# A change to a kernel

A Trainium2 kernel in Tile for eight cores. Each change is traced through the code before it is run; then its result is given, and at the end why.

## The inputs

From the reference program:

~~~python
kernel_name = 'mk_adaln_d1_jaxref_r8_d9799a'
~~~

The reference program's inputs, by name, type and shape, before any split over the cores:

~~~text
L0_attn_x: bfloat16 [8, 512, 128]
L0_attn_Wq: bfloat16 [128, 1024]
L0_attn_Wk: bfloat16 [128, 1024]
L0_attn_Wv: bfloat16 [128, 1024]
L0_attn_Wo: bfloat16 [1024, 128]
L0_attn_rel_emb: bfloat16 [32, 16]
L0_ffn_gate_w: bfloat16 [2, 128]
L0_ffn_w1: bfloat16 [2, 128, 512]
L0_ffn_b1: bfloat16 [2, 512]
L0_ffn_w2: bfloat16 [2, 512, 128]
L0_ffn_b2: bfloat16 [2, 128]
L0_ffn_sw1: bfloat16 [128, 512]
L0_ffn_sb1: bfloat16 [512]
L0_ffn_sw2: bfloat16 [512, 128]
L0_ffn_sb2: bfloat16 [128]
L0_c: bfloat16 [8, 128]
L0_wmod: bfloat16 [128, 768]
~~~

## The kernel

This version passes the check below.

~~~python
import numpy as np
import ml_dtypes
from concourse import mybir
import concourse.bass as bass
from concourse.kernels.custom_comms.mesh import tile_mesh_allgather_device
BF = mybir.dt.bfloat16
HF = mybir.dt.float16
F32 = mybir.dt.float32
AF = mybir.ActivationFunctionType
ALU = mybir.AluOpType
AX = mybir.AxisListType
BUCKET_STARTS = [0, 1, 2, 3, 4, 5, 6, 7, 8, 12, 16, 23, 32, 46, 64, 91]
ALPHA = 3.5
POOL_STEPS = (0, 1, 3, 5, 9, 11, 13)
SHARED_STEPS = (10, 12, 14, 15)
def input_shard_spec():
    b = ("core_a", "core_b", "hbm")
    return {"L0_attn_x": (b, None, None), "L0_c": (b, None)}
def _bucket(d):
    n = -d
    base = 16 if n < 0 else 0
    n = abs(n)
    return base + sum(1 for s in BUCKET_STARTS[1:] if n >= s)
def kernel(tc, ins, outs):
    nc = tc.nc
    x_d, c_d = ins["L0_attn_x"], ins["L0_c"]
    out_d = outs[0]
    groups = [list(range(8))]
    E = mybir.EngineType
    oh = np.zeros((32, 512 + 128), np.float32)
    for i in range(511):
        oh[_bucket(255 - i), i] += 1.0
        oh[15, i] -= 1.0
    oh[31, 512:] += 1.0
    oh[15, 512:] -= 1.0
    oh_d = nc.inline_tensor(oh.astype(ml_dtypes.bfloat16), name="oh_tab")
    eye = np.eye(128, dtype=np.float32)
    rev = np.kron(np.eye(2), np.eye(64)[::-1])
    idh_d = nc.inline_tensor(np.concatenate([eye, rev], 1).astype(np.float16), name="idh_tab")
    idb_d = nc.inline_tensor(eye.astype(ml_dtypes.bfloat16), name="idb_tab")
    with tc.sbuf_pool(name="const", bufs=1) as cp, tc.sbuf_pool(name="work", bufs=2) as wp, \
            tc.psum_pool(name="ps", bufs=1) as ps, tc.manual_schedule(engines={E.PE, E.Activation, E.DVE, E.Pool, E.SP}):
        def mm(out, lhsT, rhs, start, stop, **kw):
            return nc.tensor.matmul(out, lhsT, rhs, start=start, stop=stop, **kw)
        def misc(shape, dtype=F32):
            return ps.tile(shape, dtype, name="m", tag="m", bufs=4)
        def big(shape=(128, 1024), dtype=F32):
            return ps.tile(list(shape), dtype, name="S", tag="S", bufs=2, offset=0)
        def bank(i):
            return ps.tile([128, 2, 256], F32, name=f"B{i}", tag=f"B{i}", bufs=1, offset=2048 * i)
        x = cp.tile([128, 2, 2, 128], BF, name="x")
        ccol = cp.tile([128, 1], BF, name="ccol")
        idhr = cp.tile([128, 256], HF, name="idhr")
        idh = idhr[:, 0:128]
        wmod = cp.tile([128, 6, 128], BF, name="wmod")
        wk = cp.tile([128, 1024], BF, name="wk")
        wq = cp.tile([128, 1024], BF, name="wq")
        wv = cp.tile([128, 1024], BF, name="wv")
        idb = cp.tile([128, 128], BF, name="idb")
        rel = cp.tile([32, 16], BF, name="rel")
        oht = cp.tile([32, 640], BF, name="oht")
        rows = cp.tile([14, 128], BF, name="rows")
        nc.sync.dma_start(out=x[:], in_=x_d[0].rearrange("(h p b) d -> p h b d", p=128, b=2))
        nc.sync.dma_start(out=ccol[:], in_=c_d.rearrange("o d -> d o"))
        nc.gpsimd.dma_start(out=rel[:], in_=ins["L0_attn_rel_emb"][:, :])
        nc.gpsimd.dma_start(out=oht[:], in_=oh_d[:, :])
        wmod_d = ins["L0_wmod"].rearrange("k (s d) -> k s d", s=6)
        nc.sync.dma_start(out=wmod[:, 0:2, :], in_=wmod_d[:, 0:2, :])
        nc.sync.dma_start(out=idhr[:], in_=idh_d[:, :])
        nc.sync.dma_start(out=wk[:], in_=ins["L0_attn_Wk"][:, :])
        nc.sync.dma_start(out=wq[:], in_=ins["L0_attn_Wq"][:, :])
        nc.sync.dma_start(out=wv[:], in_=ins["L0_attn_Wv"][:, :])
        nc.sync.dma_start(out=wmod[:, 2:6, :], in_=wmod_d[:, 2:6, :])
        nc.sync.dma_start(out=idb[:], in_=idb_d[:, :])
        b1z = cp.tile([128, 1536], BF, name="b1z")
        wsrc = cp.tile([128, 512], BF, name="wsrc")
        nc.vector.memset(wsrc[:], 0.0)
        epsc = cp.tile([128, 1], F32, name="epsc")
        nc.vector.memset(epsc[:], 1e-5)
        tiny = cp.tile([128, 1], F32, name="tiny")
        nc.vector.memset(tiny[:], 1e-30)
        nc.scalar.preload_act_table_set("natural_log_exp_and_others")
        ones = cp.tile([128, 128], BF, name="ones")
        nc.gpsimd.memset(ones[:], 1.0)
        v = cp.tile([128, 4, 16, 65], HF, name="v")
        nc.gpsimd.memset(v[:, :, :, 64:65], 1.0)
        nc.gpsimd.memset(b1z[:], 0.0)
        nc.gpsimd.dma_start(out=b1z[0:1, 0:1024], in_=ins["L0_ffn_b1"].rearrange("(o e) h -> o (e h)", o=1))
        nc.gpsimd.dma_start(out=b1z[0:1, 1024:1536], in_=ins["L0_ffn_sb1"].rearrange("(o h) -> o h", o=1))
        nc.gpsimd.dma_start(out=rows[0:8, :], in_=ins["L0_ffn_b1"].rearrange("e (c p) -> (e c) p", p=128))
        nc.gpsimd.dma_start(out=rows[8:12, :], in_=ins["L0_ffn_sb1"].rearrange("(c p) -> c p", p=128))
        nc.gpsimd.dma_start(out=rows[12:14, :], in_=ins["L0_ffn_gate_w"][:, :])
        ones2 = cp.tile([128, 256], BF, name="ones2")
        nc.gpsimd.memset(ones2[:], 1.0)
        wps_ = [big()]
        def warm(n, w=512):
            for _ in range(n):
                mm(wps_[0][:, 0:w], wsrc[:, 0:128], wsrc[:, 0:w], True, True)
        def ln_stats(blocks, tag):
            n = len(blocks)
            st = wp.tile([128, n, 6], F32, name="st" + tag)
            mv = wp.tile([128, n, 2], F32, name="mv" + tag)
            for i, b in enumerate(blocks):
                nc.vector.bn_stats(st[:, i, :], b)
            for i, b in enumerate(blocks):
                nc.vector.bn_aggr(mv[:, i, :], st[:, i, :])
            return mv
        def ln_rstd(mv, n, tag):
            lv = wp.tile([128, n, 1], F32, name="lv" + tag)
            nc.scalar.activation(lv[:], mv[:, :, 1:2], AF.Ln, bias=epsc[:])
            rs = wp.tile([128, n, 1], F32, name="rs" + tag)
            nc.scalar.activation(rs[:], lv[:], AF.Exp, scale=-0.5)
            return rs
        en = cp.tile([128, 1], F32, name="en")
        sg = cp.tile([128, 1], F32, name="sg")
        shl = cp.tile([128, 2], BF, name="shl")
        xn = cp.tile([128, 4, 128], HF, name="xn")
        modc = cp.tile([128, 2], F32, name="modc")
        modd = cp.tile([128, 2], F32, name="modd")
        ca1, sa, cb1, sb = (t[:, j:j + 1] for t in (modc, modd) for j in range(2))
        hT = cp.tile([128, 512], HF, name="hT")
        def xnorm(eng, h, b, mv, rs):
            eng.tensor_scalar(xn[:, 2 * h + b, :], x[:, h, b, :], mv[:, b, 0:1], rs[:, b, :], ALU.subtract, ALU.mult)
        hTr = cp.tile([128, 512], HF, name="hTr")
        hp_ = {}
        def hperm(h, rev):
            t = hp_[h, rev] = misc([128, 2, 128])
            for b in range(2):
                mm(t[:, b ^ rev, :], xn[:, 2 * h + b, :], idhr[:, rev * 128:rev * 128 + 128], True, True)
        def hmod(h, rev):
            dst = (hTr if rev else hT)[:, h * 256:(h + 1) * 256].rearrange("k (p b) -> k b p", b=2)
            if rev:
                nc.scalar.activation(dst, hp_[h, rev][:], AF.Identity, bias=sa, scale=ca1)
            else:
                nc.vector.tensor_scalar(dst, hp_[h, rev][:], ca1, sa, ALU.mult, ALU.add)
        sq = cp.tile([128, 2, 8, 8], F32, name="sq")
        sqr = cp.tile([128, 16], BF, name="sqr")
        def squares(i):
            w = (wk, wq)[i]
            nc.scalar.activation(sq[:, i], w[:].rearrange("k (p s f) -> k p s f", p=8, f=16)[:, :, :, 0], AF.Square)
        def modulation(t_p, sc, sh):
            for j, sl in enumerate((sc, sh)):
                for i in range(2):
                    mm(t_p[:, j:j + 1], wmod[:, sl, :], shl[:, i:i + 1], i == 0, i == 1)
        def modulation_copy(t, t_p):
            nc.vector.tensor_scalar(t[:, 0:1], t_p[:, 0:1], 1.0, None, ALU.add)
            nc.vector.tensor_copy(t[:, 1:2], t_p[:, 1:2])
        K = {}
        warm(6)
        modc_p = misc([128, 2])
        L_p = misc([16, 512])
        ss_p = misc([128, 32])
        nc.scalar.activation(en[:], ccol[:], AF.Exp, scale=-1.0)
        mv0 = ln_stats([x[:, 0, b, :] for b in range(2)], "1")
        nc.vector.tensor_scalar(en[:], en[:], 1.0, None, ALU.add)
        nc.vector.reciprocal(sg[:], en[:])
        nc.vector.tensor_tensor(shl[:, 0:1], sg[:], ccol[:], ALU.mult)
        nc.vector.scalar_tensor_tensor(shl[:, 1:2], ccol[:], sg[:], shl[:, 0:1], ALU.mult, ALU.subtract)
        rs0 = ln_rstd(mv0, 2, "1")
        mm(L_p[:, 0:511], rel[:], oht[:, 0:511], True, True)
        mm(ss_p[:, 16:32], oht[:, 512:640], rel[:], True, True)
        EL = cp.tile([16, 512], BF, name="EL")
        nc.scalar.activation(EL[:, 0:511], L_p[:, 0:511], AF.Exp)
        mv1 = ln_stats([x[:, 1, b, :] for b in range(2)], "1")
        rs1 = ln_rstd(mv1, 2, "1")
        squares(0)
        modulation(modc_p, 1, 0)
        warm(2)
        xnorm(nc.vector, 0, 0, mv0, rs0)
        xnorm(nc.vector, 0, 1, mv0, rs0)
        hperm(0, 1)
        hperm(0, 0)
        modulation_copy(modc, modc_p)
        xnorm(nc.vector, 1, 0, mv1, rs1)
        xnorm(nc.vector, 1, 1, mv1, rs1)
        warm(1)
        hmod(0, 1)
        hperm(1, 1)
        hperm(1, 0)
        hmod(0, 0)
        squares(1)
        hmod(1, 1)
        with nc.allow_low_precision(reason="a scale estimate only"):
            nc.vector.tensor_reduce(sqr[:].rearrange("k (a p) -> k a p", a=2), sq[:], AX.X, ALU.add)
        hmod(1, 0)
        L_dram = nc.dram_tensor("L_dram", [16, 512], BF)
        E_dram = nc.dram_tensor("E_dram", [16, 512], BF)
        TE = [cp.tile([128, 2, 346], BF, name=f"TE{p}") for p in range(8)]
        def load_T(p, src):
            nc.sync.dma_start(out=TE[p][:], in_=bass.AP(src, 2 * p * 512, [[1, 128], [512, 2], [1, 346]]))
        wo = cp.tile([128, 8, 128], BF, name="wo")
        w1 = cp.tile([128, 3, 512], BF, name="w1")
        w2 = cp.tile([128, 12, 128], BF, name="w2")
        b2 = cp.tile([1, 3, 128], BF, name="b2")
        QT = [[None, None] for _ in range(8)]
        KT = [None] * 8
        def proj_k(p, halves=None, pool=misc):
            if KT[p] is None:
                KT[p] = cp.tile([128, 512], HF, name=f"KT{p}")
            for c in (halves or [slice(0, 512)]):
                t = pool([128, 512])
                mm(t[:, c], wk[:, p * 128:(p + 1) * 128], hTr[:, c], True, True)
                nc.vector.tensor_copy(KT[p][:, c], t[:, c])
        def proj_q(p, hf, copy=None, pool=misc):
            t = pool([128, 256])
            mm(t[:], wq[:, p * 128:(p + 1) * 128], hT[:, hf * 256:hf * 256 + 256], True, True)
            QT[p][hf] = cp.tile([128, 256], HF, name=f"QT{p}_{hf}")
            (copy or nc.vector.tensor_copy)(QT[p][hf][:], t[:])
        def proj_v(b, i, copy=None):
            t = misc([128, 512])
            mm(t[:], hTr[:, b * 128:(b + 1) * 128], wv[:, i * 512:(i + 1) * 512], True, True)
            (copy or nc.vector.tensor_copy)(v[:, b, i * 8:(i + 1) * 8, 0:64], t[:].rearrange("k (h d) -> k h d", d=64))
        ed = cp.tile([128, 16, 1], F32, name="ed")
        vp = cp.tile([128, 2, 16, 65], HF, name="vp")
        R = cp.tile([128, 2, 8, 4], F32, name="R")
        nshift = cp.tile([128, 8], F32, name="nshift")
        BAND = [{}, {}]
        for hf in range(2):
            for kb in range(4):
                lo = max(hf * 256, (kb - 1) * 128)
                hi = min(hf * 256 + 256, kb * 128 + 218)
                if hi > lo:
                    BAND[hf][kb] = (lo - hf * 256, lo - kb * 128 + 128, hi - lo)
        ctxn = [cp.tile([128, 2, 1024], HF, name=f"ctxn{h}") for h in range(2)]
        NS = 16
        St, Pt = {}, {}
        def scores(s, j):
            hf, p = divmod(s, 8)
            S = St[s, j] = big()
            for i in range(2):
                kb = 2 * j + i
                for h in range(2):
                    r = slice(64 * h, 64 * h + 64)
                    mm(S[:, h * 512 + i * 256:h * 512 + i * 256 + 256], KT[p][r, kb * 128:(kb + 1) * 128], QT[p][hf][r, :],
                       i == 0, False, tile_position=(64 * h, 0), skip_group_check=True)
        def expo(s, j):
            P = Pt[s, j] = wp.tile([128, 2, 2, 256], BF, name="P", tag="P", bufs=12)
            nc.scalar.activation(P[:].rearrange("k a b q -> k (a b q)"), St.pop((s, j))[:], AF.Exp, bias=nshift[:, s % 8:s % 8 + 1])
        def mult(s, j):
            hf, p = divmod(s, 8)
            for i in range(2):
                if 2 * j + i in BAND[hf]:
                    q0, t0, w = BAND[hf][2 * j + i]
                    eng = nc.gpsimd if s in POOL_STEPS or (s in SHARED_STEPS and 2 * j + i == 3) else nc.vector
                    band = Pt[s, j][:, :, i, q0:q0 + w]
                    eng.tensor_tensor(band, band, TE[p][:, :, t0:t0 + w], ALU.mult)
        def ctx_sum(s, C, kbs, first):
            hf, p = divmod(s, 8)
            for n, kb in enumerate(kbs):
                for qb in range(2):
                    for h in range(2):
                        vt = vp[:, kb - 2] if (kb > 2 * hf + qb + 1) else v[:, kb]
                        mm(C[:, qb * 2 + h, :], Pt[s, kb // 2][:, h, kb % 2, qb * 128:(qb + 1) * 128], vt[:, 2 * p + h, :],
                           first and n == 0 and qb == 0 and h == 0, not first and n == 1, skip_group_check=True)
        def ctx(s):
            hf, p = divmod(s, 8)
            C = misc([128, 4, 65])
            for qb in range(2):
                for h in range(2):
                    for kb in range(4):
                        vt = vp[:, kb - 2] if (kb > 2 * hf + qb + 1) else v[:, kb]
                        mm(C[:, qb * 2 + h, :], Pt[s, kb // 2][:, h, kb % 2, qb * 128:(qb + 1) * 128], vt[:, 2 * p + h, :],
                           kb == 0, kb == 3)
            ctx_norm(s, C)
        def ctx_norm(s, C):
            hf, p = divmod(s, 8)
            del Pt[s, 0], Pt[s, 1]
            nc.vector.reciprocal(R[:, hf, p, :], C[:, :, 64])
            nc.vector.tensor_tensor(
                ctxn[hf][:, :, p * 128:(p + 1) * 128].rearrange("k q (h d) -> k q h d", h=2),
                C[:, :, 0:64].rearrange("k (q h) d -> k q h d", q=2),
                R[:, hf, p, :].rearrange("k (q h o) -> k q h o", q=2, o=1).to_broadcast([128, 2, 2, 64]), ALU.mult)
        def late_a():
            m_p = misc([128, 4])
            modulation(m_p[:, 0:2], 4, 3)
            modulation(m_p[:, 2:4], 2, 5)
            modulation_copy(modd, m_p[:, 0:2])
            lo, g = cp.tile([128, 2], F32, name="lo"), cp.tile([128, 2], F32, name="g")
            nc.vector.tensor_scalar(lo[:], m_p[:, 2:4], -0.25, None, ALU.min)
            nc.vector.scalar_tensor_tensor(g[:], m_p[:, 2:4], 0.25, lo[:], ALU.max, ALU.subtract)
            nc.vector.scalar_tensor_tensor(g[:], m_p[:, 2:4], 0.0, g[:], ALU.is_ge, ALU.mult)
            gh = cp.tile([128, 2, 2], BF, name="gh")
            nc.vector.tensor_tensor(g[:], g[:], lo[:], ALU.add)
            nc.vector.tensor_copy(gh[:, 0, :], g[:])
            nc.vector.tensor_tensor(gh[:, 1, :], g[:], gh[:, 0, :], ALU.subtract)
            gr = K["gr"] = cp.tile([128, 4, 128], BF, name="gr")
            nc.gpsimd.tensor_copy(gr[:], gh[:].rearrange("k t s -> k (t s)").unsqueeze(2).to_broadcast([128, 4, 128]))
            rT_p = misc([128, 14], BF)
            nc.tensor.transpose(rT_p[:], rows[:], idb[0:14, 0:14])
            rT = K["rT"] = cp.tile([128, 14], F32, name="rT")
            nc.vector.tensor_copy(rT[:], rT_p[:])
            ng = cp.tile([128, 1], F32, name="ng")
            g0r = K["g0r"] = cp.tile([128, 2, 128], BF, name="g0r")
            nc.gpsimd.tensor_copy(g0r[:, 0, :], rT[:, 12:13].to_broadcast([128, 128]))
            nc.gpsimd.tensor_scalar(ng[:], rT[:, 13:14], -1.0, None, ALU.mult)
            nc.gpsimd.tensor_copy(g0r[:, 1, :], ng[:].to_broadcast([128, 128]))
        def late_b():
            g_p = misc([128, 2, 128])
            for s in range(2):
                for t in range(2):
                    mm(g_p[:, s, :], K["gr"][:, 2 * t + s, :], idb[:], t == 0, t == 1)
            ga = K["ga"] = cp.tile([128, 256], F32, name="ga")
            nc.vector.tensor_copy(ga[:], g_p[:].rearrange("k a d -> k (a d)"))
        def late_c():
            ga = K["ga"]
            wos = K["wos"] = cp.tile([128, 8, 128], BF, name="wos")
            nc.gpsimd.tensor_tensor(wos[:], wo[:], ga[:, 0:128].unsqueeze(1).to_broadcast([128, 8, 128]), ALU.mult)
        def late_d():
            ga = K["ga"]
            w2s = K["w2s"] = cp.tile([128, 12, 128], BF, name="w2s")
            nc.gpsimd.tensor_tensor(w2s[:], w2[:], ga[:, 128:256].unsqueeze(1).to_broadcast([128, 12, 128]), ALU.mult)
        def late_e():
            bt = misc([128, 128])
            for e in range(3):
                mm(bt[:], ones[0:1, :], b2[:, e, :], e == 0, e == 2)
            b2r = K["b2r"] = cp.tile([128, 128], F32, name="b2r")
            nc.vector.tensor_tensor(b2r[:], bt[:], K["ga"][:, 128:256], ALU.mult)
        ctxT = [cp.tile([128, 8, 256], HF, name=f"ctxT{h}") for h in range(2)]
        W = [{}, {}]
        def tr(hf, p0, n, copy=None, pool=misc):
            tp = pool([128, n, 256], HF)
            for i in range(n):
                for qb in range(2):
                    nc.tensor.transpose(tp[:, i, qb * 128:(qb + 1) * 128],
                                        ctxn[hf][:, qb, (p0 + i) * 128:(p0 + i + 1) * 128], idh[:])
            (copy or nc.vector.tensor_copy)(ctxT[hf][:, p0:p0 + n, :], tp[:])
        def attn_out(hf, pairs=range(8)):
            w = W[hf]
            if 0 in pairs:
                w["o_p"] = misc([128, 2, 128])
            for p in pairs:
                for b in range(2):
                    mm(w["o_p"][:, b, :], ctxT[hf][:, p, b::2], K["wos"][:, p, :], p == 0 and b == 0, False, skip_group_check=True)
        def x1_stats(hf):
            w = W[hf]
            for b in range(2):
                mm(w["o_p"][:, b, :], idb[:], x[:, hf, b, :], False, True, skip_group_check=True)
            st = wp.tile([128, 2, 6], F32, name="st2", tag="st2")
            w["mv"] = wp.tile([128, 2, 2], F32, name="mv2", tag="mv2")
            for b in range(2):
                nc.vector.bn_stats(st[:, b, :], w["o_p"][:, b, :])
            for b in range(2):
                nc.vector.bn_aggr(w["mv"][:, b, :], st[:, b, :])
        def x1_keep(hf):
            w = W[hf]
            x1b = w["x1b"] = wp.tile([128, 258], F32, name="x1b", tag="x1b")
            nc.gpsimd.memset(x1b[:, 256:258], 0.0)
            nc.vector.tensor_tensor(x1b[:, 0:256].rearrange("k (b d) -> k b d", b=2), w["o_p"][:],
                                    K["b2r"][:].unsqueeze(1).to_broadcast([128, 2, 128]), ALU.add)
        def ln2_rstd(hf):
            W[hf]["rs"] = ln_rstd(W[hf]["mv"], 2, "2")
        def ln2_norm(hf):
            w = W[hf]
            w["n2"] = wp.tile([128, 2, 128], HF, name="n2", tag="n2")
            for b in range(2):
                nc.vector.tensor_scalar(w["n2"][:, b, :], w["o_p"][:, b, :], w["mv"][:, b, 0:1], w["rs"][:, b, :], ALU.subtract, ALU.mult)
        def ln2_mod(hf):
            w = W[hf]
            h2_p = misc([128, 256], HF)
            for b in range(2):
                nc.tensor.transpose(h2_p[:, b * 128:(b + 1) * 128], w["n2"][:, b, :], idh[:])
            h2 = w["h2"] = wp.tile([128, 256], HF, name="h2", tag="h2")
            nc.vector.tensor_scalar(h2[:], h2_p[:], cb1, sb, ALU.mult, ALU.add)
            w["hid"] = wp.tile([128, 12, 256], BF, name="hid", tag="hid")
        def gate(hf):
            w = W[hf]
            h2 = w["h2"]
            gd = misc([128, 256])
            for t in range(2):
                mm(gd[:], K["g0r"][:, t, :], h2[:], t == 0, t == 1)
            mk = w["mk"] = wp.tile([128, 2, 256], HF, name="mk", tag="mk")
            nc.vector.scalar_tensor_tensor(mk[:, 0, :], gd[:], 0.0, h2[:], ALU.is_ge, ALU.mult)
            nc.vector.tensor_tensor(mk[:, 1, :], h2[:], mk[:, 0, :], ALU.subtract)
        def hidden(hf, k, hp, eng, later=None):
            w = W[hf]
            e, ch = divmod(k, 4)
            rhs = w["h2"][:] if e == 2 else w["mk"][:, e, :]
            mm(hp, w1[:, e, ch * 128:(ch + 1) * 128], rhs, True, True)
            rT = K["rT"]
            def relu():
                if eng is nc.scalar:
                    nc.scalar.activation(w["hid"][:, k, :], hp, AF.Relu, bias=rT[:, k:k + 1])
                else:
                    nc.vector.tensor_scalar(w["hid"][:, k, :], hp, rT[:, k:k + 1], 0.0, ALU.add, ALU.max)
            if later is None:
                relu()
            else:
                later.append(relu)
        def hidden_bias(t, g):
            for i in range(2):
                k = ORDER[2 * g + i]
                mm(t[:, i, :], b1z[:, k * 128:(k + 1) * 128], ones2[:], i == 0, False, skip_group_check=True)
        def hidden_sum(hf, t, g):
            w = W[hf]
            for i in range(2):
                e, ch = divmod(ORDER[2 * g + i], 4)
                rhs = w["h2"][:] if e == 2 else w["mk"][:, e, :]
                mm(t[:, i, :], w1[:, e, ch * 128:(ch + 1) * 128], rhs, False, True, skip_group_check=True)
        def hidden_relu(hf, t, g, eng):
            k = ORDER[2 * g]
            o = W[hf]["hid"][:, k:k + 2, :]
            if eng is nc.scalar:
                nc.scalar.activation(o, t[:], AF.Relu)
            else:
                nc.vector.tensor_scalar(o, t[:], 0.0, None, ALU.max)
        ORDER = [8, 9, 10, 11, 0, 1, 2, 3, 4, 5, 6, 7]
        def down(hf, ks=range(12), pool=misc):
            w = W[hf]
            if 0 in ks:
                w["f_p"] = pool([128, 2, 128])
            for n in ks:
                for b in range(2):
                    mm(w["f_p"][:, b, :], w["hid"][:, ORDER[n], b * 128:(b + 1) * 128], K["w2s"][:, ORDER[n], :],
                       n == 0 and b == 0, n == 11, skip_group_check=True)
        def finish(hf):
            w = W[hf]
            w["fin"] = wp.tile([128, 258], BF, name="fin", tag="fin")
            nc.vector.tensor_tensor(w["fin"][:, 0:256], w["f_p"][:].rearrange("k b d -> k (b d)"), w["x1b"][:, 0:256], ALU.add)
            nc.gpsimd.tensor_copy(w["fin"][:, 256:258], ones[:, 0:2])
        def send(hf):
            n = 2 if hf else 1
            m = 128 // n
            pieces = [wp.tile([m, 8, 258], BF, name=f"every{n}{i}") for i in range(n)]
            with tc.collective(replica_groups=groups, shared_outs=[t[:] for t in pieces], sems=n) as cc:
                incs = [cc.remote_dma_broadcast_einops(t[:], W[hf]["fin"][i * m:(i + 1) * m, :], remote_sem=cc.sems[i], repeat="R p f -> S p R f")
                        for i, t in enumerate(pieces)]
                for i, t in enumerate(pieces):
                    cc.wait_inc(cc.sems[i], incs[i], acquire=[t[:]])
            for i, t in enumerate(pieces):
                t0 = hf * 256 + i * 2 * m
                nc.sync.dma_start(out=out_d[:, t0:t0 + 2 * m, :].rearrange("r (p b) d -> p r (b d)", b=2), in_=t[:, :, 0:256])
            return pieces[0]
        def check_rows():
            mx = wp.tile([128, 2], F32, name="mx")
            nc.vector.tensor_reduce(mx[:, 0:1], R[:], AX.XYZ, ALU.max)
            nc.vector.tensor_reduce(mx[:, 1:2], R[:], AX.XYZ, ALU.min)
            bad = wp.tile([128, 2], BF, name="bad")
            nc.gpsimd.tensor_scalar(bad[:, 0:1], mx[:, 0:1], 1e30, None, ALU.is_gt)
            nc.gpsimd.tensor_scalar(bad[:, 1:2], mx[:, 1:2], 1e-30, None, ALU.is_lt)
            K["bad"] = bad
        def exact_attention():
            l_p = misc([16, 512])
            mm(l_p[:, 0:511], rel[:], oht[:, 0:511], True, True)
            L = wp.tile([16, 512], BF, name="L")
            nc.vector.tensor_copy(L[:, 0:511], l_p[:, 0:511])
            nc.sync.dma_start(out=L_dram[:, 0:511], in_=L[:, 0:511])
            for p in range(8):
                load_T(p, L_dram)
            d_p = misc([128, 16])
            mm(d_p[:], oht[:, 512:640], rel[:], True, True)
            dl = wp.tile([128, 16], F32, name="dl")
            nc.vector.tensor_copy(dl[:], d_p[:])
            for h in range(16):
                p, r = h // 2, slice(64 * (h % 2), 64 * (h % 2) + 64)
                for q in range(4):
                    hf, qb = divmod(q, 2)
                    S = misc([128, 512])
                    band = [kb for kb in range(4) if abs(kb - q) <= 1]
                    mm(S[:], QT[p][hf][r, qb * 128:(qb + 1) * 128], KT[p][r, :], True, False, tile_position=(64 * (h % 2), 0), skip_group_check=True)
                    for kb in band:
                        t0 = (q - kb) * 128 + 128
                        w = min(128, 346 - t0)
                        mm(S[0:w, kb * 128:(kb + 1) * 128], TE[p][:, h % 2, t0:t0 + w], idb[:], False, kb == band[-1], skip_group_check=True)
                    sb = wp.tile([128, 512], F32, name="xs", tag="xs")
                    far = min(512, (q + 2) * 128)
                    nc.vector.tensor_copy(sb[:, 0:far], S[:, 0:far])
                    if far < 512:
                        nc.vector.tensor_scalar(sb[:, far:512], S[:, far:512], dl[:, h:h + 1], None, ALU.add)
                    m = wp.tile([128, 3], F32, name="xm", tag="xm")
                    nc.vector.tensor_reduce(m[:, 0:1], sb[:], AX.X, ALU.max)
                    nc.vector.tensor_scalar(m[:, 1:2], m[:, 0:1], -1.0, None, ALU.mult)
                    Pq = wp.tile([128, 512], HF, name="xp", tag="xp")
                    nc.scalar.activation(Pq[:], sb[:], AF.Exp, bias=m[:, 1:2])
                    Pt_p = misc([128, 4, 128], HF)
                    for kb in range(4):
                        nc.tensor.transpose(Pt_p[:, kb, :], Pq[:, kb * 128:(kb + 1) * 128], idh[:])
                    Pk = wp.tile([128, 4, 128], HF, name="xk", tag="xk")
                    nc.vector.tensor_copy(Pk[:], Pt_p[:])
                    C = misc([128, 65])
                    for kb in range(4):
                        mm(C[:], Pk[:, kb, :], v[:, kb, h, :], kb == 0, kb == 3)
                    nc.vector.reciprocal(m[:, 2:3], C[:, 64:65])
                    nc.vector.tensor_scalar(ctxn[hf][:, qb, h * 64:(h + 1) * 64], C[:, 0:64], m[:, 2:3], None, ALU.mult)
        def fallback(every):
            cnt = wp.tile([1, 1], F32, name="cnt")
            nc.vector.tensor_reduce(cnt[:], every[0:1, :, 256:258], AX.XYZ, ALU.add)
            cnti = wp.tile([1, 1], mybir.dt.int32, name="cnti")
            nc.vector.tensor_copy(cnti[:], cnt[:])
            rv = nc.values_load(cnti[:], min_val=0, max_val=4096)
            with tc.If(rv > 0):
                exact_attention()
                for hf in range(2):
                    tr(hf, 0, 4)
                    tr(hf, 4, 4)
                    attn_out(hf)
                    x1_stats(hf)
                    x1_keep(hf)
                    ln2_rstd(hf)
                    ln2_norm(hf)
                    ln2_mod(hf)
                    gate(hf)
                    for k in range(12):
                        hp = misc([128, 256])
                        hidden(hf, k, hp[:], nc.vector)
                    down(hf)
                    finish(hf)
                    send(hf)
        proj_k(0, [slice(0, 256)])
        proj_q(0, 0, nc.scalar.copy)
        mm(ss_p[:, 0:16], ones[:], sqr[:], True, True)
        prod = cp.tile([128, 8], F32, name="prod")
        nc.vector.tensor_copy(prod[:], ss_p[:, 0:8])
        nc.vector.tensor_tensor(prod[:], prod[:], ss_p[:, 8:16], ALU.mult)
        proj_k(0, [slice(256, 512)])
        nc.scalar.activation(prod[:], prod[:], AF.Ln, bias=tiny[:])
        nc.scalar.activation(prod[:], prod[:], AF.Exp, scale=0.5)
        nc.scalar.mul(nshift[:], prod[:], -ALPHA)
        scores(0, 0)
        scores(0, 1)
        expo(0, 0)
        nc.scalar.activation(ed[:, :, 0], ss_p[:, 16:32], AF.Exp)
        proj_q(1, 0)
        proj_k(1)
        proj_v(0, 0)
        nc.sync.dma_start(out=E_dram[:, 0:511], in_=EL[:, 0:511])
        load_T(0, E_dram)
        load_T(1, E_dram)
        for p in range(2, 8):
            load_T(p, E_dram)
        nc.sync.dma_start(out=wo[:], in_=ins["L0_attn_Wo"].rearrange("(c p) d -> p c d", p=128))
        nc.sync.dma_start(out=w1[:, 0:2, :], in_=ins["L0_ffn_w1"].rearrange("e d h -> d e h"))
        nc.sync.dma_start(out=w1[:, 2, :], in_=ins["L0_ffn_sw1"][:, :])
        nc.sync.dma_start(out=w2[:, 0:8, :], in_=ins["L0_ffn_w2"].rearrange("e (c p) d -> p (e c) d", p=128))
        nc.sync.dma_start(out=w2[:, 8:12, :], in_=ins["L0_ffn_sw2"].rearrange("(c p) d -> p c d", p=128))
        nc.sync.dma_start(out=b2[:, 0:2, :], in_=ins["L0_ffn_b2"].rearrange("(o e) d -> o e d", o=1))
        nc.sync.dma_start(out=b2[:, 2, :], in_=ins["L0_ffn_sb2"].rearrange("(o d) -> o d", o=1))
        def vprime(i):
            for kb in range(2):
                o = vp[:, kb, 8 * i:8 * i + 8]
                nc.gpsimd.tensor_tensor(o, v[:, 2 + kb, 8 * i:8 * i + 8], ed[:, 8 * i:8 * i + 8].to_broadcast([128, 8, 65]), ALU.mult)
        hA = list(ORDER)
        later = []
        def hid(eng=nc.vector):
            hp = misc([128, 256])
            hidden(0, hA.pop(0), hp[:], eng, later if eng is nc.scalar else None)
        K_, Q_, V_ = (lambda p: lambda: proj_k(p)), (lambda p, h: lambda: proj_q(p, h)), (lambda b, i: lambda: proj_v(b, i))
        QA = lambda p: lambda: proj_q(p, 0, nc.scalar.copy)
        def hid2(t):
            for i in range(2):
                hidden(0, hA.pop(0), t[:, i, :], nc.scalar, later)
        C_ = lambda s: lambda: ctx(s)
        call = lambda f, *a: lambda: f(*a)
        hidS = call(hid, nc.scalar)
        work = {
            0: [V_(1, 0)],
            1: [QA(2), K_(2)],
            2: [V_(2, 0), V_(3, 0), call(vprime, 0)],
            3: [Q_(3, 0), K_(3)],
            4: [late_a, V_(0, 1)],
            5: [QA(4), K_(4)],
            6: [V_(1, 1), V_(2, 1)],
            7: [Q_(5, 0), K_(5), C_(0)],
            8: [V_(3, 1), QA(6), late_b, C_(2)],
            9: [K_(6), C_(1)],
            10: [Q_(7, 0), K_(7)],
            11: [late_c, C_(3)],
            12: [Q_(0, 1), C_(4)],
            13: [late_d, late_e],
            14: [Q_(1, 1)],
            15: [C_(5)],
            16: [Q_(2, 1), C_(6)],
            17: [call(tr, 0, 0, 4)],
            18: [Q_(3, 1), C_(7)],
            19: [call(attn_out, 0, range(4))],
            20: [Q_(4, 1), call(tr, 0, 4, 4)],
            21: [C_(8)],
            22: [Q_(5, 1), call(attn_out, 0, range(4, 8)), call(x1_stats, 0), call(x1_keep, 0)],
            23: [C_(9), call(ln2_rstd, 0)],
            24: [call(ln2_norm, 0), Q_(6, 1), C_(10)],
            25: [call(ln2_mod, 0)],
            26: [Q_(7, 1), call(gate, 0), hid],
            27: [hid, C_(11)],
            28: [hid, C_(12)],
            29: [call(tr, 1, 0, 4), hid],
            30: [C_(13)],
            31: [lambda: hid2(bank(2)), C_(14)],
        }
        unit = lambda u: (u // 2, u % 2 ^ (u // 2 == NS - 1))
        for u in range(2 * NS):
            s, j = divmod(u, 2)
            if u and u + 1 < 2 * NS:
                scores(*unit(u + 1))
            if u:
                expo(*unit(u))
            while later:
                later.pop(0)()
            if s in POOL_STEPS and s != 1:
                mult(s, j)
            if (s, j) == (2, 0):
                mult(1, 0)
                mult(1, 1)
            if (s, j) == (4, 1):
                vprime(1)
            if u and (u - 1) // 2 not in POOL_STEPS:
                mult(*unit(u - 1))
            for f in work[u]:
                f()
        def flush():
            while later:
                later.pop(0)()
        flush()
        mult(*unit(2 * NS - 1))
        attn_out(1, range(4))
        down(0, range(4))
        C15 = misc([128, 4, 65])
        ctx_sum(NS - 1, C15, (2, 3), True)
        hid2(bank(3))
        tr(1, 4, 3, nc.scalar.copy)
        flush()
        ctx_sum(NS - 1, C15, (0, 1), False)
        ctx_norm(NS - 1, C15)
        hid2(bank(0))
        flush()
        attn_out(1, [4, 5, 6])
        tr(1, 7, 1)
        hid2(bank(1))
        flush()
        attn_out(1, [7])
        x1_stats(1)
        ln2_rstd(1)
        down(0, range(4, 8))
        x1_keep(1)
        down(0, range(8, 12))
        ln2_norm(1)
        finish(0)
        send(0)
        tiles = [bank(i) for i in (2, 3, 0, 1)]
        for g in range(2):
            hidden_bias(tiles[g], g)
        ln2_mod(1)
        for g in (2, 3):
            hidden_bias(tiles[g], g)
        tiles += [misc([128, 2, 256]) for g in range(2)]
        hidden_bias(tiles[4], 4)
        gate(1)
        hidden_bias(tiles[5], 5)
        check_rows()
        f = [misc([128, 130]) for b in range(2)]
        def down1(g):
            for b in range(2) if g == 5 else [None]:
                for n in (2 * g, 2 * g + 1):
                    for c in range(2) if b is None else [b]:
                        mm(f[c][:, 0:128], W[1]["hid"][:, ORDER[n], c * 128:(c + 1) * 128], K["w2s"][:, ORDER[n], :],
                           n == 0, n == 11, skip_group_check=True)
        def step(g, eng):
            hidden_sum(1, tiles[g], g)
            hidden_relu(1, tiles[g], g, eng)
        step(0, nc.scalar)
        step(1, nc.scalar)
        step(2, nc.vector)
        step(3, nc.scalar)
        down1(0)
        step(4, nc.vector)
        step(5, nc.scalar)
        mm(f[1][:, 128:130], ones[:], K["bad"][:], False, True, skip_group_check=True)
        for g in range(1, 6):
            down1(g)
        fin = W[1]["fin"] = wp.tile([128, 258], BF, name="fin", tag="fin")
        nc.vector.tensor_tensor(fin[:, 0:128], f[0][:, 0:128], W[1]["x1b"][:, 0:128], ALU.add)
        nc.vector.tensor_tensor(fin[:, 128:258], f[1][:], W[1]["x1b"][:, 128:258], ALU.add)
        fallback(send(1))
~~~

## The check

Each version is built for the chip and then run in the instruction-level simulator with its race detector on. The run must end, and the outputs must be finite and agree with the reference within bounds. A version can fail by a data race, a semaphore race, a deadlock, NaN or inf, wrong values, a read of memory that it has not written, or a refusal by the build. The simulator fills memory that was never written with NaN and refuses most reads of bytes that still belong to an earlier tile. Tile gives a tile its slot at its first write; tiles of one tag take their slots in the order in which the code first writes them, while other ready work may be reordered; a deadlock over slots is found when the kernel is built.

## Change 1, to the kernel above

~~~diff
--- before.py
+++ after.py
@@ -124,17 +124,17 @@
         hTr = cp.tile([128, 512], HF, name="hTr")
         hp_ = {}
         def hperm(h, rev):
-            t = hp_[h, rev] = misc([128, 2, 128])
+            t = bank(2 + rev) if h else misc([128, 2, 128])
+            hp_[h, rev] = t[:, :, 0:128]
             for b in range(2):
-                mm(t[:, b ^ rev, :], xn[:, 2 * h + b, :], idhr[:, rev * 128:rev * 128 + 128], True, True)
+                mm(t[:, b ^ rev, 0:128], xn[:, 2 * h + b, :], idhr[:, rev * 128:rev * 128 + 128], True, True)
         def hmod(h, rev):
             dst = (hTr if rev else hT)[:, h * 256:(h + 1) * 256].rearrange("k (p b) -> k b p", b=2)
             if rev:
-                nc.scalar.activation(dst, hp_[h, rev][:], AF.Identity, bias=sa, scale=ca1)
+                nc.scalar.activation(dst, hp_[h, rev], AF.Identity, bias=sa, scale=ca1)
             else:
-                nc.vector.tensor_scalar(dst, hp_[h, rev][:], ca1, sa, ALU.mult, ALU.add)
-        sq = cp.tile([128, 2, 8, 8], F32, name="sq")
-        sqr = cp.tile([128, 16], BF, name="sqr")
+                nc.vector.tensor_scalar(dst, hp_[h, rev], ca1, sa, ALU.mult, ALU.add)
+        sq = cp.tile([128, 2, 8, 8], BF, name="sq")
         def squares(i):
             w = (wk, wq)[i]
             nc.scalar.activation(sq[:, i], w[:].rearrange("k (p s f) -> k p s f", p=8, f=16)[:, :, :, 0], AF.Square)
@@ -161,6 +161,8 @@
         mm(ss_p[:, 16:32], oht[:, 512:640], rel[:], True, True)
         EL = cp.tile([16, 512], BF, name="EL")
         nc.scalar.activation(EL[:, 0:511], L_p[:, 0:511], AF.Exp)
+        ed = cp.tile([128, 16, 1], F32, name="ed")
+        nc.scalar.activation(ed[:, :, 0], ss_p[:, 16:32], AF.Exp)
         mv1 = ln_stats([x[:, 1, b, :] for b in range(2)], "1")
         rs1 = ln_rstd(mv1, 2, "1")
         squares(0)
@@ -180,9 +182,6 @@
         hmod(0, 0)
         squares(1)
         hmod(1, 1)
-        with nc.allow_low_precision(reason="a scale estimate only"):
-            nc.vector.tensor_reduce(sqr[:].rearrange("k (a p) -> k a p", a=2), sq[:], AX.X, ALU.add)
-        hmod(1, 0)
         L_dram = nc.dram_tensor("L_dram", [16, 512], BF)
         E_dram = nc.dram_tensor("E_dram", [16, 512], BF)
         TE = [cp.tile([128, 2, 346], BF, name=f"TE{p}") for p in range(8)]
@@ -210,7 +209,6 @@
             t = misc([128, 512])
             mm(t[:], hTr[:, b * 128:(b + 1) * 128], wv[:, i * 512:(i + 1) * 512], True, True)
             (copy or nc.vector.tensor_copy)(v[:, b, i * 8:(i + 1) * 8, 0:64], t[:].rearrange("k (h d) -> k h d", d=64))
-        ed = cp.tile([128, 16, 1], F32, name="ed")
         vp = cp.tile([128, 2, 16, 65], HF, name="vp")
         R = cp.tile([128, 2, 8, 4], F32, name="R")
         nshift = cp.tile([128, 8], F32, name="nshift")
@@ -270,25 +268,33 @@
                 ctxn[hf][:, :, p * 128:(p + 1) * 128].rearrange("k q (h d) -> k q h d", h=2),
                 C[:, :, 0:64].rearrange("k (q h) d -> k q h d", q=2),
                 R[:, hf, p, :].rearrange("k (q h o) -> k q h o", q=2, o=1).to_broadcast([128, 2, 2, 64]), ALU.mult)
+        late = {}
         def late_a():
             m_p = misc([128, 4])
             modulation(m_p[:, 0:2], 4, 3)
             modulation(m_p[:, 2:4], 2, 5)
-            modulation_copy(modd, m_p[:, 0:2])
-            lo, g = cp.tile([128, 2], F32, name="lo"), cp.tile([128, 2], F32, name="g")
-            nc.vector.tensor_scalar(lo[:], m_p[:, 2:4], -0.25, None, ALU.min)
-            nc.vector.scalar_tensor_tensor(g[:], m_p[:, 2:4], 0.25, lo[:], ALU.max, ALU.subtract)
-            nc.vector.scalar_tensor_tensor(g[:], m_p[:, 2:4], 0.0, g[:], ALU.is_ge, ALU.mult)
-            gh = cp.tile([128, 2, 2], BF, name="gh")
-            nc.vector.tensor_tensor(g[:], g[:], lo[:], ALU.add)
-            nc.vector.tensor_copy(gh[:, 0, :], g[:])
-            nc.vector.tensor_tensor(gh[:, 1, :], g[:], gh[:, 0, :], ALU.subtract)
-            gr = K["gr"] = cp.tile([128, 4, 128], BF, name="gr")
-            nc.gpsimd.tensor_copy(gr[:], gh[:].rearrange("k t s -> k (t s)").unsqueeze(2).to_broadcast([128, 4, 128]))
+            mg = late["m"] = cp.tile([128, 4], F32, name="mg")
+            nc.vector.tensor_copy(mg[:], m_p[:])
             rT_p = misc([128, 14], BF)
             nc.tensor.transpose(rT_p[:], rows[:], idb[0:14, 0:14])
             rT = K["rT"] = cp.tile([128, 14], F32, name="rT")
             nc.vector.tensor_copy(rT[:], rT_p[:])
+        lo, g = cp.tile([128, 2], F32, name="lo"), cp.tile([128, 2], F32, name="g")
+        gh = cp.tile([128, 2, 2], BF, name="gh")
+        late_dve = [
+            lambda: nc.vector.tensor_scalar(lo[:], late["m"][:, 2:4], -0.25, None, ALU.min),
+            lambda: nc.vector.scalar_tensor_tensor(g[:], late["m"][:, 2:4], 0.25, lo[:], ALU.max, ALU.subtract),
+            lambda: nc.vector.scalar_tensor_tensor(g[:], late["m"][:, 2:4], 0.0, g[:], ALU.is_ge, ALU.mult),
+            lambda: nc.vector.tensor_tensor(g[:], g[:], lo[:], ALU.add),
+            lambda: nc.vector.tensor_copy(gh[:, 0, :], g[:]),
+            lambda: nc.vector.tensor_tensor(gh[:, 1, :], g[:], gh[:, 0, :], ALU.subtract),
+            lambda: modulation_copy(modd, late["m"][:, 0:2]),
+        ]
+        def late_g():
+            gr = K["gr"] = cp.tile([128, 4, 128], BF, name="gr")
+            nc.gpsimd.tensor_copy(gr[:], gh[:].rearrange("k t s -> k (t s)").unsqueeze(2).to_broadcast([128, 4, 128]))
+        def late_h():
+            rT = K["rT"]
             ng = cp.tile([128, 1], F32, name="ng")
             g0r = K["g0r"] = cp.tile([128, 2, 128], BF, name="g0r")
             nc.gpsimd.tensor_copy(g0r[:, 0, :], rT[:, 12:13].to_broadcast([128, 128]))
@@ -507,18 +513,19 @@
                     send(hf)
         proj_k(0, [slice(0, 256)])
         proj_q(0, 0, nc.scalar.copy)
-        mm(ss_p[:, 0:16], ones[:], sqr[:], True, True)
+        for i in range(8):
+            mm(ss_p[:, 0:16], ones[:], sq[:, :, :, i], i == 0, i == 7, skip_group_check=True)
         prod = cp.tile([128, 8], F32, name="prod")
         nc.vector.tensor_copy(prod[:], ss_p[:, 0:8])
         nc.vector.tensor_tensor(prod[:], prod[:], ss_p[:, 8:16], ALU.mult)
         proj_k(0, [slice(256, 512)])
+        hmod(1, 0)
         nc.scalar.activation(prod[:], prod[:], AF.Ln, bias=tiny[:])
         nc.scalar.activation(prod[:], prod[:], AF.Exp, scale=0.5)
         nc.scalar.mul(nshift[:], prod[:], -ALPHA)
         scores(0, 0)
         scores(0, 1)
         expo(0, 0)
-        nc.scalar.activation(ed[:, :, 0], ss_p[:, 16:32], AF.Exp)
         proj_q(1, 0)
         proj_k(1)
         proj_v(0, 0)
@@ -556,21 +563,21 @@
             1: [QA(2), K_(2)],
             2: [V_(2, 0), V_(3, 0), call(vprime, 0)],
             3: [Q_(3, 0), K_(3)],
-            4: [late_a, V_(0, 1)],
+            4: [call(mult, 1, 0), call(mult, 1, 1), V_(0, 1)],
             5: [QA(4), K_(4)],
-            6: [V_(1, 1), V_(2, 1)],
-            7: [Q_(5, 0), K_(5), C_(0)],
-            8: [V_(3, 1), QA(6), late_b, C_(2)],
-            9: [K_(6), C_(1)],
-            10: [Q_(7, 0), K_(7)],
-            11: [late_c, C_(3)],
-            12: [Q_(0, 1), C_(4)],
-            13: [late_d, late_e],
-            14: [Q_(1, 1)],
+            6: [V_(1, 1), late_a],
+            7: [QA(5), K_(5), C_(0)],
+            8: [V_(2, 1), C_(2)],
+            9: [QA(6), K_(6), C_(1)],
+            10: [V_(3, 1), call(vprime, 1), call(mult, 5, 0)],
+            11: [QA(7), K_(7), call(mult, 5, 1), late_g, C_(3)],
+            12: [Q_(0, 1), late_b],
+            13: [late_c, C_(4)],
+            14: [late_d, Q_(1, 1), late_e],
             15: [C_(5)],
             16: [Q_(2, 1), C_(6)],
             17: [call(tr, 0, 0, 4)],
-            18: [Q_(3, 1), C_(7)],
+            18: [Q_(3, 1), C_(7), late_h],
             19: [call(attn_out, 0, range(4))],
             20: [Q_(4, 1), call(tr, 0, 4, 4)],
             21: [C_(8)],
@@ -594,24 +601,22 @@
                 expo(*unit(u))
             while later:
                 later.pop(0)()
-            if s in POOL_STEPS and s != 1:
+            if s in POOL_STEPS and s not in (1, 5):
                 mult(s, j)
-            if (s, j) == (2, 0):
-                mult(1, 0)
-                mult(1, 1)
-            if (s, j) == (4, 1):
-                vprime(1)
             if u and (u - 1) // 2 not in POOL_STEPS:
                 mult(*unit(u - 1))
             for f in work[u]:
                 f()
+            if u > 6 and late_dve:
+                late_dve.pop(0)()
+                if u in (9, 10):
+                    late_dve.pop(0)()
         def flush():
             while later:
                 later.pop(0)()
         flush()
         mult(*unit(2 * NS - 1))
         attn_out(1, range(4))
-        down(0, range(4))
         C15 = misc([128, 4, 65])
         ctx_sum(NS - 1, C15, (2, 3), True)
         hid2(bank(3))
@@ -619,12 +624,15 @@
         flush()
         ctx_sum(NS - 1, C15, (0, 1), False)
         ctx_norm(NS - 1, C15)
+        check_rows()
         hid2(bank(0))
         flush()
+        down(0, range(2))
         attn_out(1, [4, 5, 6])
         tr(1, 7, 1)
         hid2(bank(1))
         flush()
+        down(0, range(2, 4))
         attn_out(1, [7])
         x1_stats(1)
         ln2_rstd(1)
@@ -644,7 +652,6 @@
         hidden_bias(tiles[4], 4)
         gate(1)
         hidden_bias(tiles[5], 5)
-        check_rows()
         f = [misc([128, 130]) for b in range(2)]
         def down1(g):
             for b in range(2) if g == 5 else [None]:
~~~

### Trace

1. The diff in order, facts only.
- `hperm`: half 1 writes `bank(2)`/`bank(3)` ([128,2,256] F32, one 2 KiB PSUM bank each, offsets 4096 and 6144) instead of tag `m`; only columns 0:128 of each row are used.
- `sq` becomes BF and `sqr` goes; eight accumulating matmuls into `ss_p[:, 0:16]` replace the reduce.
- `ed` is made and written earlier.
- `hmod(1, 0)` moves behind the second `proj_k(0, ...)`.
- `late_a` is split into the copy `mg`, seven `late_dve` lambdas, `late_g` and `late_h`.
- The `work` table is rearranged; `mult(1,*)`, `mult(5,*)` and `vprime(1)` are now called from it; `QA(5)` and `QA(7)` copy on ScalarE.
- The tail: `down(0, range(4))` is split and moved; `check_rows` moves up.

2. Banks. Tag `S` has two slots of 4096 bytes from offset 0: slot 0 is banks 0-1, slot 1 is banks 2-3. Tag `m` covers the other four. Can `bank(3)` hit live warm-up data? `wps_` is last written by `warm(1)`, which stands before `hperm(1, 1)`, so even in slot 1 it is finished first. Both writers are TensorE, and the Trainium skill's PSUM page states that matmuls start and complete in program order.

3. Do scores overwrite these banks before they are read? `scores(0, 0)` is the next `big()`, probably slot 1. Readers are `hmod(1, 1)` on ScalarE and `hmod(1, 0)` on VectorE. Both are traced before `scores(0, 0)`, the second directly after `proj_k(0, [slice(256, 512)])`. If it takes slot 1, the score matmul must wait for both overlapping tiles to be released. The kernel already declares that `B*` and `S` overlap, and at u=31 puts `bank(2)` on the bytes of an S tile read by `expo`; cross-tag tracking by address is thus needed there too, in the opposite direction. No wait cycle forms: `hmod(1, 0)` needs only `hperm(1, 0)` and `modc`, both earlier than the scores.

4. Does a changed S parity break u=31? If unit 0 takes slot 0 instead, unit 31 sits in slot 1. `expo(*unit(31))` is issued before `work[31]`, so `bank(2)` only waits longer for a reader already queued. Neither parity deadlocks.

5. Slots of `m` at the start. First writes: `L_p`, `ss_p`, `modc_p`, hp(0,1) fill four; hp(0,0) takes the place of `L_p` after the `EL` exp, which depends on nothing later. Half 1 no longer needs slots. `proj_k`, `proj_q` and `proj_k` follow while `ss_p` stays until the `prod` product; `modc_p` and the hp(0,*) tiles free theirs. Demand drops against before.

6. The squares. `sq[:, i]` is written for i=0,1 by ScalarE. Matmul i=0 clears the bank's bits and writes columns 0:16; i=1..7 add. Output column 8a+p gets the sum over k and i of `sq[k,a,p,i]`, the old quantity. Does the start destroy columns 16:32? It clears bits, not data, and `ed` has already read them. Nothing else starts a group in that bank between i=0 and i=7. The operand `sq[:, :, :, i]` is [128,2,8] with steps 64 and 8, one stride-8 run of 16 elements, against a [128,16] output: 16 elements on both sides. A stricter rank check is not shown. BF16 squares give about 0.4 % error each, averaged, and only move the exponent shift, which cancels in the normalisation.

7. `ed`: written after matmul `ss_p[:, 16:32]`, first read by `vprime(0)` at u=2. Its source group is closed (start and stop true) in front of it. The later group start is a WAR in the same tile, which is tracked.

8. `hmod(1, 0)` writes `hT[:, 256:512]`. First reader is `proj_q(0, 1)` at u=12. `proj_q(0..7, 0)` read 0:256 only.

9. `late_dve`, seven entries. u=7 pops `lo`; u=8 the first `g`; u=9 `is_ge` and the add; u=10 both `gh` halves; u=11 the `modd` copy. `late["m"]` is written at u=6. `late_g` at u=11 reads complete `gh`. Do the closures over `lo` and `g` see other values? The BAND loop assigns `lo` before the tiles are made, and `for g in range(2)` runs after the u loop. The names hold. `late_b` at 12 has `gr`; `late_c` at 13 and `late_d`, `late_e` at 14 have `ga`; `late_h` at 18 has `rT`, and `gate(0)` at 26 reads `g0r`. `ln2_mod(0)` at 25 reads `modd`. The formerly PSUM inputs are now SBUF at partition 0 beside `lo`/`g` at partition 0: the same quadrant, so the Vector page's hang condition is not met.

10. Projections against scores. Unit 10 (s=5) is scored at u=9; `QA(5)`, `K_(5)` are at 7. Unit 12 is scored at 11; s=6 is projected at 9. Unit 14 is scored at 13; s=7 is at 11. Unit 16 is scored at 15; `Q_(0,1)` is at 12. All precede their reads.

11. V and v'. `V_(0,1)`, `(1,1)`, `(2,1)`, `(3,1)` are at 4, 6, 8, 10, then `vprime(1)` at 10. First user of heads 8 and 9 is `ctx(4)` at 13. Each half of `vp` is written before being read.

12. Band products. s=0: once per j. s=1: both at u=4, same point as before, read by `ctx(1)` at 9. s=5: j=0 at u=10 and j=1 at u=11, each after its `expo`; the loop excludes 5 and the `(u-1)//2` rule excludes it as well, so exactly once each. `ctx(5)` is at 15. Unit 9 is multiplied at u=10 before `ctx(4)`.

13. P slots, 12. At most eight tiles exist before `ctx(0)` at u=7. `expo` at u=12 makes 13 with 8 released (0, 2, 1, 3), so 5 live; u=13 gives 6. No deadlock.

14. Tail. `check_rows` follows `ctx_norm(15)`, with all 64 `R` values per partition written (C_(14) at 31). `down(0, range(2))` allocates `f_p` after `C15` is released; live `m` tiles are `o_p`, `f_p` and the transpose, three. Ranges 0-1, 2-3, 4-7, 8-11 cover twelve once; the start is at n=0, b=0 and the bank is private. `bad` is read later by the `f[1]` matmul.

15. Weighing. No read precedes its writer, no slot cycle appears, and the arithmetic is unchanged up to rounding. The riskiest new access is the score write over banks 2-3 after the `hperm(1, *)` tiles; it closes by `hmod(1, 0)` being placed before `scores(0, 0)` plus tile ordering over the declared offsets. A smaller doubt is the three-dimensional `sq` operand, whose element count agrees. The forecast is a pass.

Verdict before the run: it passes the check (chance of passing: 78 in 100).

### Result

The version passed the check.

## Why change 1 passed

A near version read memory that it had not written, or went out of bounds:

~~~text
concourse.bass_interp.WorkerFailure: Worker process crashed during simulation: 1 (exit code 1), 2 (exit code 1), 3 (exit code 1), 4 (exit code 1), 5 (exit code 1), 6 (exit code 1), 7 (exit code 1), 8 (exit code 1)
Worker 1 raised RuntimeError: Attempt to read data for sbuf tensor gh_246 (id: 62) accessed memory that's partially uninitialized
(The other workers' errors are in this exception's `raised`, and on stderr.)
~~~

From that version to this one:

~~~diff
--- before.py
+++ after.py
@@ -610,5 +610,5 @@
             if u > 6 and late_dve:
                 late_dve.pop(0)()
-                if u == 10:
+                if u in (9, 10):
                     late_dve.pop(0)()
         def flush():
~~~

The easiest place to break is the hand count of `late_dve` against `late_g`. In the loop, `for f in work[u]: f()` runs before the pops, so `late_g`, listed under 11, sees only what was popped up to u=10. It reads all of `gh[:]`, [128, 2, 2], and needs six entries done, the last being the write of `gh[:, 1, :]`.

With `if u in (9, 10):` the pops are one at 7, one at 8, two at 9 and two at 10: `lo` at 7, the first write of `g` at 8, its `is_ge` step and the add at 9, then both halves of `gh` at 10. That is six, and only the `modd` copy is left for u=11.

With `if u == 10:` only five are popped by then. `gh[:, 0, :]` is written at 10, but `gh[:, 1, :]` comes at u=11, after `late_g` in the code. The message says `gh_246` is "partially uninitialized", which fits one half written and the other not. It names no reader, but `late_g` is the only reader of the second half.

The rule is program order: a read traced before its writer gets no dependency on it. It follows from the code, and the message confirms it. `late["m"]` is set by `late_a` at 6, before the first pop.

The trace in hindsight. The forecast was right. Step 9 decided it: it listed the pops by trip and stated that `late_g` at u=11 finds `gh` complete, which recounts to six pops by u=10. It did not spell out that `work[u]` runs before the pops, on which the near version's failure turns. As for false steps: none was found here.

The simulator pass settles the open doubts of steps 6 and 15 for the build and the check: the `sq[:, :, :, i]` operand against 16 output columns is accepted, and BF squares keep the values within bounds. It also settles, for the schedule run, the reuse of banks 2 and 3 by `scores(0, 0)` in step 3. Nothing was run on a chip.

To carry over. When a chain is cut into entries popped once per loop trip, count the pops finished before the trip in which the consumer is called, and note whether that trip calls its work before or after its own pop.
